# A change to a kernel

A Trainium2 kernel in raw Bass. Each change is traced through the code before it is run; then its result is given, and at the end why.

## The inputs

The reference program's inputs, by name, type and shape:

~~~text
x: float32 [8, 512, 512]
ctx_1024: float32 [8, 120, 512]
mask_Bx1xSxS2_ik1: int32 [8, 1, 512, 120]
L0_xattn_wq: float32 [512, 512]
L0_xattn_bq: float32 [512]
L0_xattn_wk: float32 [512, 512]
L0_xattn_bk: float32 [512]
L0_xattn_wv: float32 [512, 512]
L0_xattn_bv: float32 [512]
L0_xattn_wo: float32 [512, 512]
L0_xattn_bo: float32 [512]
L0_ffn_w1: float32 [2048, 512]
L0_ffn_b1: float32 [2048]
L0_ffn_w2: float32 [512, 2048]
L0_ffn_b2: float32 [512]
~~~

## The kernel

This version passes the check below. Parts that the changes do not touch are left out, as marked.

~~~python
from contextlib import ExitStack
import concourse.bass as bass
from concourse import mybir
ALU = mybir.AluOpType
ACT = mybir.ActivationFunctionType
F32 = mybir.dt.float32
F32R = mybir.dt.float32r
BF16 = mybir.dt.bfloat16
I32 = mybir.dt.int32
U8 = mybir.dt.uint8
AX_X = mybir.AxisListType.X
P = 128
# ... lines 13 to 19 left out
MAGIC = 12582912.0
def xattn_bitffn_kernel(nc, x, ctx_in, mask, wq, bq, wk, bk, wv, bv, wo, bo, w1, b1, w2, b2, out):
    NB, S, D = x.shape
    S2 = ctx_in.shape[1]
    F = w1.shape[0]
    HD = 32
    HG = P // HD
    G = D // P
    T = S // P
    KD = D // P
    KF = F // P
    U = G * T
    CH = 512
    FC = F // CH
    GK = HG * S2
    SCALE = float(HD) ** -0.5
    assert S == CH and D == CH and GK <= CH and T == G and FC == 4 and KF == 16 and NB > 2
# ... lines 37 to 40 left out
    UP0, GELU0, SQ0, ABS0, QH0, HF0, DOWN0, YOUT0 = 14, 17, 18, 18, 19, 21, 22, 24
    XR = 6
    QR = 6
    TURNS, PROJ, MASK_AT, HIDE_AT, X_AT, CTX_AT, STATS_AT, LN1_AT = {}, {2: ("v", 0, 0)}, {}, {}, {}, {}, {}, {}
    for b in range(1, NB):
# ... lines 46 to 54 left out
        for u, (kind, k) in turns.items():
            TURNS[base + u] = (kind, b, k)
        for u, (kind, g) in proj.items():
            PROJ[base + u] = (kind, b, g)
        MASK_AT[base + 9] = b
        HIDE_AT[base + 11] = b
        for i in range(2):
            STATS_AT[base + stats[i]] = (b, (2 * i, 2 * i + 1))
            LN1_AT.setdefault(base + norm[i], []).append((b, i))
        if b + 1 < NB:
            X_AT[base + (10 if b == 1 else 6)] = b + 1
            CTX_AT[base + 11] = b + 1
# ... lines 67 to 83 stand in the diff
    Y = [("x", 0, 0), ("k", 0, 0)]
    for n in range(NU):
# ... lines 86 to 98 stand in the diff
        k = tile_at(n, DOWN0)
        if k is not None:
            Y.append(("d", k, 0))
    AJ += [("w", NT - 2, 0), ("o", NT - 1, 0), ("w", NT - 1, 0)]
    Y.append(("d", NT - 5, 0))
    YT_N = {use: i for i, use in enumerate(YT)}
    AJ_N = {use: i for i, use in enumerate(AJ)}
    Y_N = {use: i for i, use in enumerate(Y)}
    YT_ACT = {use: i for i, use in enumerate(use for use in YT if use[0] != "k")}
    AJ_ACT = {use: i for i, use in enumerate(use for use in AJ if use[0] in ("q", "k", "o"))}
    with ExitStack() as stack:
        def sb(name, shape, dt=F32):
            return stack.enter_context(nc.sbuf_tensor(name, shape, dt))
# ... lines 112 to 115 left out
        ident = sb("ident", [P, P])
# ... lines 117 to 120 left out
        bv_row = sb("bv_row", [S2, D])
        bo_row = sb("bo_row", [P, D])
        b1_row = sb("b1_row", [P, F])
        b2_row = sb("b2_row", [P, D])
        wq_h = sb("wq_h", [P, KD, D], F32R)
        wq_l = sb("wq_l", [P, KD, D], F32R)
        wo_h = sb("wo_h", [P, KD, D], F32R)
        wo_l = sb("wo_l", [P, KD, D], F32R)
        wk_s = sb("wk_s", [P, KD, D])
        wv_s = sb("wv_s", [P, KD, D])
        w1T = sb("w1T", [P, KD, F], BF16)
        w2T = sb("w2T", [P, KF, D], BF16)
        w_abs = sb("w_abs", [P, 2, 4])
        w_mean = sb("w_mean", [P, 2])
        w_inv = sb("w_inv", [P, 2])
        w_deq = sb("w_deq", [P, 2])
        xn = sb("xn", [P, T, D])
        xnT_h = sb("xnT_h", [P, KD, S], F32R)
        xnT_l = sb("xnT_l", [P, KD, S], F32R)
        ctx_k = sb("ctx_k", [P, D])
# ... lines 141 to 144 left out
        v_s = sb("v_s", [S2, 2, D])
# ... lines 146 to 157 left out
        x2 = sb("x2", [P, XR, D])
        yw = sb("yw", [P, 2, D])
        bn2 = sb("bn2", [P, T, 6])
        mv2 = sb("mv2", [P, T, 2])
        yq = sb("yq", [P, 6, T])
        y_deq = sb("y_deq", [P, 8])
# ... lines 164 to 169 stand in the diff
        q_hT = sb("q_hT", [P, 2, KF, P], BF16)
        ones = q_xT[:, 0, 0:2].rearrange("p k q -> p (k q)").bitcast(F32)
        mask0_in = yw[:].rearrange("p a d -> p (a d)").bitcast(I32)[:, 0:T * S2].rearrange("p (t c) -> p t c", t=T)
        stage = x2[:, 0:T].rearrange("p t d -> p (t d)")
        q_h_tail = xn[:, 0:2].rearrange("p t d -> p (t d)").bitcast(BF16)
        sq_tail = xn[:, 2:4].rearrange("p t d -> p (t d)").bitcast(BF16)
        ps_s = [psum(f"ps_s{i}", [P, CH]) for i in range(HG)]
        ps_t = psum("ps_t", [P, CH])
        ps_a = psum("ps_a", [P, CH])
        ps_z = psum("ps_z", [P, CH])
# ... lines 180 to 186 stand in the diff
            xres_ready x2_ready ln2_part ln2_stats y_sub y_abs y_scales y_magic qx_ready y_math ydeq_ready x2b2_ready
            z_full z_evac gelu_done sq_done h_abs h_scales h_magic qh_ready h_rms hdeq_ready y_full y_evac last_magic qh_last""".split()
        names += [f"piece{p}_in" for p in range(8)] + [f"first{t}_in" for t in range(T)]
        names += [f"res{i}_in" for i in range(XR)] + [f"out{i}" for i in range(XR)]
        names += [f"qxT{i}_in" for i in range(3)] + [f"qhT{i}_in" for i in range(2)]
        s = {n: sem(n) for n in names}
        def wait(eng, name, count):
            if count > 0:
                eng.wait_ge(s[name], count)
        x_v = x.rearrange("b (t p) d -> b p t d", p=P)
        xt_v = x.rearrange("b (t p) d -> b t p d", p=P)
        mask_v = mask.rearrange("b o (t p) k -> (b o) p t k", p=P)
        out_v = out.rearrange("b (t p) d -> b t p d", p=P)
        w1_v = w1.rearrange("(j c p) d -> j p c d", p=P, c=KF // 4)
# ... lines 201 to 207 stand in the diff
        def y_bank(k):
            return ps_t if k >= NT - 4 and k % 2 == 0 else ps_y
        def rounded(k):
            return q_h_tail if k >= NT - 4 and k % 2 else q_h[:]
        def z_bank(j):
            return (ps_z, ps_s[0], ps_s[1])[(j - Z0) % 3] if j > Z0 else ps_z
        def turn_bank(use):
            i = YT_N[use]
            return (ps_t, ps_y, ps_z, ps_s[1], ps_s[2], ps_y)[i] if i < FIRST else ps_y
        def q_bank(a, g):
# ... lines 218 to 227 stand in the diff
            def load_piece(p):
                m, j = divmod(p, 4)
                if m == 0:
                    dst, src = piece_buf[p].rearrange("p (c d) -> p c d", d=D), w1_v[j]
                else:
                    dst, src = piece_buf[p], w2_v[j]
                sp.dma_start(dst, src).then_inc(s[f"piece{p}_in"], 16)
# ... lines 235 to 241 stand in the diff
                wait(sp, "qx_ready", k + 1)
                wait(sp, "z_full", FC * (k - 2))
                sp.dma_start_transpose(q_xT[:, k % 3], q_x[:, k % 2]).then_inc(s[f"qxT{k % 3}_in"], 16)
            def turn_h(k):
                if k == NT - 1:
                    sp.wait_ge(s["qh_last"], 1)
# ... lines 248 to 253 stand in the diff
                wait(sp, "y_evac", k + 1)
                sp.dma_start(out_v[b, t], x2[:, x2_at(k)]).then_inc(s[f"out{x2_at(k)}"], 16)
            def slot(n):
# ... lines 257 to 266 stand in the diff
                    store(k)
                k = tile_at(n, RX0)
                if k is not None:
                    turn_x(k)
                k = tile_at(n, LOAD0)
                if k is not None:
                    load_residual(k)
                k = tile_at(n, QH0)
                if k is not None:
                    turn_h(k)
                if n in MASK_AT:
                    b = MASK_AT[n]
                    wait(sp, "turn_full", YT_N[("k", b, 0)] + 1)
                    sp.dma_start(mask_in, mask_v[b]).then_inc(s["mask_in"], 16)
                if n in X_AT:
                    b = X_AT[n]
                    wait(sp, "turn_full", YT_N[("x", b - 1, 3)] + 1)
                    sp.dma_start(xn[:], x_v[b]).then_inc(s["x_in"], 16)
                if n in CTX_AT:
                    b = CTX_AT[n]
                    wait(sp, "hidden_ready", b)
                    sp.dma_start(ctx_s, ctx_in[b]).then_inc(s["ctx_in"], 16)
            for t in range(T):
                sp.dma_start(xn[:, t], xt_v[0, t]).then_inc(s[f"first{t}_in"], 16)
            sp.dma_start(ctx_s, ctx_in[0]).then_inc(s["ctx_in"], 16)
            sp.dma_start(stage.rearrange("p (k n) -> p k n", k=KD), wq.rearrange("(k p) n -> p k n", p=P)
                         ).then_inc(s["wq_in"], 16)
            sp.dma_start(wk_s[:], wk.rearrange("(k p) n -> p k n", p=P)).then_inc(s["wk_in"], 16)
            sp.dma_start(mask0_in, mask_v[0]).then_inc(s["mask_in"], 16)
            for p in range(4):
                load_piece(p)
            sp.dma_start(wv_s[:], wv.rearrange("(k p) n -> p k n", p=P)).then_inc(s["wv_in"], 16)
            wait(sp, "turn_full", YT_N[("x", 0, 3)] + 1)
            sp.dma_start(xn[:], x_v[1]).then_inc(s["x_in"], 16)
            wait(sp, "turn_full", YT_N[("k", 0, 0)] + 1)
            sp.dma_start(ctx_s, ctx_in[1]).then_inc(s["ctx_in"], 16)
            sp.wait_ge(s["wq_split"], 1)
            sp.dma_start(stage.rearrange("p (k n) -> p k n", k=KD), wo.rearrange("(k p) n -> p k n", p=P)
# ... lines 305 to 310 stand in the diff
            for n in range(NU):
                slot(n)
            turn_x(29)
            store(26)
            turn_x(30)
# ... lines 316 to 324 left out
            for i in range(XR):
                wait(sp, f"out{i}", 16 * len(range((i - 4) % XR, NT, XR)))
        @block.tensor
        def _(pe):
            def wait_free(use):
                kind, a, k = use
                if kind == "x":
                    wait(pe, "xT_low", KD * a + k + 1)
                elif kind == "k":
                    wait(pe, "keyT_ready", a + 1)
# ... lines 335 to 341 stand in the diff
                if YT_N[use] >= FIRST or use[0] == "k":
                    wait_free(Y[Y_N[use] - 1])
                return turn_bank(use)
            def a_bank(use):
                i = AJ_N[use]
                if i >= 1:
                    kind, a, g = AJ[i - 1]
                    if kind == "w":
                        wait(pe, "x2_ready", a + 1)
                    elif kind == "o":
# ... lines 352 to 357 stand in the diff
            def product3(bank, k, kinds):
                for i, (w, m) in enumerate(kinds):
                    last = nc.tensor.matmul(bank, w, m, start=(k == 0 and i == 0), stop=(k == KD - 1 and i == 2))
                return last
            def turn_xn(a, k):
                bank = turn_free(("x", a, k))
                wait(pe, "xn_ready", T * (a + 1))
                for t in range(T):
                    last = nc.tensor.transpose(bank[:, t * P:(t + 1) * P], xn[:, t, k * P:(k + 1) * P], ident[:])
                last.then_inc(s["turn_full"], 1)
            def turn_ctx(a):
                bank = turn_free(("c", a, 0))
                wait(pe, "ctx_in", 16 * (a + 1))
                for k in range(KD):
                    last = nc.tensor.transpose(bank[:, k * S2:(k + 1) * S2], ctx_s[:, k * P:(k + 1) * P],
                                               ident[0:S2, 0:S2])
                last.then_inc(s["turn_full"], 1)
            def turn_keys(a):
                bank = turn_free(("k", a, 0))
                wait(pe, "a_evac", AJ_ACT[("k", a, 0)] + 1)
                for g in range(G):
                    last = nc.tensor.transpose(bank[:, g * S2:(g + 1) * S2], ctx_s[:, g * P:(g + 1) * P],
                                               ident[0:S2, 0:S2])
                last.then_inc(s["turn_full"], 1)
            def project_ctx(a, what, w):
                bank = k_bank(a) if what == "k" and a == 0 else a_bank((what, a, 0))
                wait(pe, "turn_evac", YT_ACT[("c", a, 0)] + 1)
                for k in range(KD):
                    last = nc.tensor.matmul(bank[0:S2, :], ctxT[:, k], w[:, k], start=(k == 0), stop=(k == KD - 1))
                last.then_inc(s["a_full"], 1)
            def project_q(a, g):
                bank = q_bank(a, g) if a == 0 else a_bank(("q", a, g))
                if g == 0:
                    wait(pe, "xT_low", KD * (a + 1))
                for k in range(KD):
                    wh, wl = wq_h[:, k, g * P:(g + 1) * P], wq_l[:, k, g * P:(g + 1) * P]
                    last = product3(bank[:], k, ((wh, xnT_h[:, k]), (wh, xnT_l[:, k]), (wl, xnT_h[:, k])))
                last.then_inc(s["a_full"], 1)
            def scores(k):
# ... lines 397 to 401 left out
                for g in range(G):
                    for i in range(HG):
                        rows = slice(i * HD, (i + 1) * HD)
                        last = nc.tensor.matmul(ps_s[i][:, g * S2:(g + 1) * S2], qT[rows, k % QR, g],
                                                keyT[rows, a % 2, g], start=True, stop=True)
                last.then_inc(s["sc_full"], 1)
            def turn_probs(n):
# ... lines 409 to 412 left out
                for g in range(G):
                    last = nc.tensor.transpose(ps_t[0:S2, g * P:(g + 1) * P], prob[:, n % 3, g * S2:(g + 1) * S2],
                                               ident[:])
                last.then_inc(s["p_full"], 1)
            def attend(k):
                a = k // T
                bank = a_bank(("o", k, 0))
                wait(pe, "v_ready", a + 1)
                wait(pe, "p_evac", G * k + HG)
                for g in range(G):
                    for i in range(HG):
                        h = g * HG + i
                        last = nc.tensor.matmul(bank[i * HD:(i + 1) * HD, g * P:(g + 1) * P],
                                                v_s[:, a % 2, h * HD:(h + 1) * HD], probT[0:S2, i, g],
                                                start=True, stop=True)
                last.then_inc(s["a_full"], 1)
            def project_out(k):
                bank = a_bank(("w", k, 0))
                if k == 0:
                    pe.wait_ge(s["wo_split"], 1)
                for g in range(KD):
                    oh, ol = oT_h[:, k % 2, g], oT_l[:, k % 2, g]
                    last = product3(bank[:], g, ((oh, wo_h[:, g]), (oh, wo_l[:, g]), (ol, wo_h[:, g])))
                last.then_inc(s["a_full"], 1)
# ... lines 437 to 443 stand in the diff
                else:
                    wait(pe, "z_evac", j - 2)
                    if j <= Z0 + 2:
                        pe.wait_ge(s["exp_done"], NU)
                if c == 0:
                    wait(pe, f"qxT{k % 3}_in", 16 * (k // 3 + 1))
                bank = z_bank(j)
                for i in range(KD):
                    last = nc.tensor.matmul(bank[:], q_xT[:, k % 3, i], w1T[:, i, c * CH:(c + 1) * CH],
                                            start=(i == 0), stop=(i == KD - 1))
                last.then_inc(s["z_full"], 1)
# ... lines 455 to 461 stand in the diff
                        wait(pe, "p_evac", NU)
                        wait(pe, "y_evac", k - 1)
                    wait(pe, f"qhT{k % 2}_in", 16 * (k // 2 + 1))
                for f in range(8 * half, 8 * half + 8):
# ... lines 466 to 491 stand in the diff
                k = tile_at(n, ATT0)
# ... lines 493 to 501 stand in the diff
                    scores(n // G)
                if n in PROJ:
                    kind, b, g = PROJ[n]
                    if kind == "q":
                        project_q(b, g)
                    else:
                        if kind == "v" and b == 0:
                            pe.wait_ge(s["wv_in"], 16)
                        project_ctx(b, kind, wk_s if kind == "k" else wv_s)
# ... lines 511 to 518 stand in the diff
                        turn_xn(b, k)
                    elif kind == "c":
                        turn_ctx(b)
                    else:
                        turn_keys(b)
                for half in range(2):
                    k = tile_at(n, DOWN0 + half)
                    if k is not None:
                        ffn_down(k, half)
            def keep_busy(times):
                for _ in range(times):
                    nc.tensor.transpose(ps_s[0][:, 0:P], ident[:], ident[:])
            def first_q(w, m, i):
                for k in range(KD):
                    last = nc.tensor.matmul(ps_a[:], w[:, k, 0:P], m[:, k], start=(i == 0 and k == 0),
                                            stop=(i == 2 and k == KD - 1))
                return last
# ... lines 536 to 544 left out
            pe.wait_ge(s["xT_low"], KD)
            first_q(wq_h, xnT_l, 1)
            pe.wait_ge(s["wk_in"], 16)
            project_ctx(0, "k", wk_s)
            pe.wait_ge(s["wq_split"], 1)
            first_q(wq_l, xnT_h, 2).then_inc(s["a_full"], 1)
# ... lines 551 to 557 stand in the diff
            ffn_up(28, 2)
            ffn_up(28, 3)
            project_out(30)
            turn_probs(NU - 2)
            ffn_up(29, 0)
# ... lines 563 to 578 left out
        def _(act):
            def evac_turn(use):
                kind, a, k = use
                wait(act, "turn_full", YT_N[use] + 1)
                bank = turn_bank(use)
                if kind == "x":
                    nc.scalar.copy(xnT_h[:, k], bank[:]).then_inc(s["turn_evac"], 1)
                else:
                    nc.scalar.copy(ctxT[:], bank[:, 0:KD * S2].rearrange("p (k c) -> p k c", k=KD)
                                   ).then_inc(s["turn_evac"], 1)
            def evac_probs(n):
                k, i = divmod(n, G)
                if i == 0 and k > 0:
                    wait(act, "a_full", AJ_N[("o", k - 1, 0)] + 1)
# ... lines 593 to 595 left out
            def evac_q(a, g):
                wait(act, "a_full", AJ_N[("q", a, g)] + 1)
                first = T * a % QR
                whole = min(T, QR - first)
                last = nc.scalar.activation(qT[:, first:first + whole, g],
                                            q_bank(a, g)[:, 0:whole * P].rearrange("p (t q) -> p t q", q=P),
                                            ACT.Identity, bias=bq_col[:, g:g + 1], scale=SCALE)
                if whole < T:
                    last = nc.scalar.activation(qT[:, 0:T - whole, g],
                                                ps_a[:, whole * P:CH].rearrange("p (t q) -> p t q", q=P),
                                                ACT.Identity, bias=bq_col[:, g:g + 1], scale=SCALE)
                last.then_inc(s["a_evac"], 1)
            def evac_o(k):
                wait(act, "a_full", AJ_N[("o", k, 0)] + 1)
                nc.scalar.copy(oT_h[:, k % 2], ps_a[:].rearrange("p (g q) -> p g q", g=G)).then_inc(s["a_evac"], 1)
            def evac_keys(a):
                wait(act, "a_full", AJ_N[("k", a, 0)] + 1)
                nc.scalar.copy(ctx_s, k_bank(a)[0:S2, :]).then_inc(s["a_evac"], 1)
            def exps(n):
                wait(act, "sc_max", n + 1)
                wait(act, "p_full", n - 2)
                for g in range(G):
                    last = nc.scalar.activation(prob[:, n % 3, g * S2:(g + 1) * S2],
                                                ps_s[n % HG][:, g * S2:(g + 1) * S2], ACT.Exp,
                                                bias=nmax[:, n % 4, g:g + 1], accum_out=psums[:, n % 4, g:g + 1])
                last.then_inc(s["exp_done"], 1)
            def gelu(k):
                wait(act, "z_evac", FC * (k + 1))
                nc.scalar.activation(hid[:, k % 2], hid[:, k % 2], ACT.Gelu).then_inc(s["gelu_done"], 1)
            def square_h(k):
# ... lines 626 to 628 left out
                elif k > 0:
                    wait(act, f"qhT{(k - 1) % 2}_in", 16 * ((k - 1) // 2 + 1))
                nc.scalar.activation(sq_tail if k >= NT - 4 else q_h[:], hid[:, k % 2], ACT.Square, accum_out=hs[:, 0, k % T:k % T + 1]
                                     ).then_inc(s["sq_done"], 1)
            def sum_abs(p):
                act.wait_ge(s[f"piece{p}_in"], 16)
                wait(act, "abs_act", SUM_ACT.index(p))
# ... lines 636 to 653 stand in the diff
                    evac_q(*PROJ[n - 1][1:])
                if n - 1 in TURNS and TURNS[n - 1][0] != "k":
                    evac_turn(TURNS[n - 1])
                if n > 0:
                    exps(n - 1)
                k = tile_at(n, ATT0)
                if k is not None:
# ... lines 661 to 668 stand in the diff
                if n in PROJ and PROJ[n][0] == "k" and n % G == 2:
                    evac_keys(PROJ[n][1])
                if n in PROJ and PROJ[n][0] == "q" and n % G == 2:
                    evac_q(*PROJ[n][1:])
                k = tile_at(n, SQ0)
                if k is not None:
# ... lines 675 to 678 left out
                if k is not None:
# ... lines 680 to 707 left out
        def _(dve):
            v = nc.vector
            def xT_low(a, k):
                wait(dve, "turn_evac", YT_ACT[("x", a, k)] + 1)
                v.tensor_tensor(xnT_l[:, k], turn_bank(("x", a, k))[:], xnT_h[:, k].bitcast(F32), ALU.subtract
                                ).then_inc(s["xT_low"], 1)
            def oT_low(k):
                wait(dve, "a_evac", AJ_ACT[("o", k, 0)] + 1)
                v.tensor_tensor(oT_l[:, k % 2], ps_a[:].rearrange("p (g q) -> p g q", g=G),
                                oT_h[:, k % 2].bitcast(F32), ALU.subtract).then_inc(s["oT_low"], 1)
            def add_bv(a):
                if a == 0:
                    dve.wait_ge(s["bv_in"], 16)
                wait(dve, "a_full", AJ_N[("v", a, 0)] + 1)
                v.tensor_tensor(v_s[:, a % 2], ps_a[0:S2, :], bv_row[:], ALU.add).then_inc(s["v_ready"], 1)
            def add_bk(a):
                wait(dve, "turn_full", YT_N[("k", a, 0)] + 1)
                v.tensor_tensor(keyT[:, a % 2],
                                turn_bank(("k", a, 0))[:, 0:G * S2].rearrange("p (g c) -> p g c", g=G),
                                bk_col[:].unsqueeze(2).to_broadcast([P, G, S2]), ALU.add
                                ).then_inc(s["keyT_ready"], 1)
            def ln1_stats(a, t):
                if a == 0:
                    dve.wait_ge(s[f"first{t}_in"], 16)
# ... lines 732 to 739 left out
            def softmax_max(n):
                k, i = divmod(n, G)
# ... lines 742 to 748 left out
                v.tensor_reduce(out=nmax[:, n % 4], in_=sc, op=ALU.max, axis=AX_X, negate=True
# ... lines 750 to 753 left out
            def residual(k):
                wait(dve, "xres_ready", k + 1)
                wait(dve, "a_full", AJ_N[("w", k, 0)] + 1)
                v.tensor_tensor(x2[:, x2_at(k)], ps_a[:], x2[:, x2_at(k)], ALU.add).then_inc(s["x2_ready"], 1)
# ... lines 758 to 763 left out
            def ln2_scales(k):
# ... lines 765 to 770 left out
                v.tensor_reduce(out=yq[:, 0, t:t + 1], in_=yw[:, k % 2], op=ALU.max, axis=AX_X,
                                apply_absolute_value=True).then_inc(s["y_abs"], 1)
                wait(dve, "y_abs", k + 1)
                v.tensor_scalar(yq[:, 1, t:t + 1], yq[:, 0, t:t + 1], Y_FLOOR, 1.0 / QMAX, ALU.max, ALU.mult
                                ).then_inc(s["y_scales"], 1)
# ... lines 776 to 781 stand in the diff
                wait(dve, "z_full", FC * k + c + 1)
                v.scalar_tensor_tensor(hid[:, k % 2, c * CH:(c + 1) * CH], z_bank(FC * k + c)[:],
                                       y_deq[:, k % 8:k % 8 + 1], b1_row[:, c * CH:(c + 1) * CH], ALU.mult, ALU.add
                                       ).then_inc(s["z_evac"], 1)
            def h_scale(k):
                t = k % T
                wait(dve, "gelu_done", k + 1)
                v.tensor_reduce(out=hs[:, 3, t:t + 1], in_=hid[:, k % 2], op=ALU.max, axis=AX_X,
                                apply_absolute_value=True).then_inc(s["h_abs"], 1)
                wait(dve, "h_abs", k + 1)
                v.tensor_scalar(hs[:, 4, t:t + 1], hs[:, 3, t:t + 1], H_FLOOR, 1.0 / QMAX, ALU.max, ALU.mult
# ... lines 793 to 795 left out
            def evac_down(k):
# ... lines 797 to 799 left out
                v.scalar_tensor_tensor(x2[:, x2_at(k)], y_bank(k)[:], h_deq[:, k % T:k % T + 1], x2[:, x2_at(k)], ALU.mult,
                                       ALU.add).then_inc(s["y_evac"], 1)
            def round_last(k):
                t = k % T
                wait(dve, "h_scales", 2 * k + 2)
                wait(dve, "sq_done", k + 1)
                v.tensor_scalar(hid[:, k % 2], hid[:, k % 2], hs[:, 5, t:t + 1], MAGIC, ALU.mult, ALU.add
                                ).then_inc(s["last_magic"], 1)
# ... lines 808 to 816 stand in the diff
                                ).then_inc(s["w_stats"], 1)
                dve.wait_ge(s["w_stats"], 4 * m + 2)
                v.reciprocal(w_inv[:, m:m + 1], w_mean[:, m:m + 1]).then_inc(s["w_stats"], 1)
                v.tensor_scalar(w_deq[:, m:m + 1], w_mean[:, m:m + 1], 1.0 / QMAX, None, ALU.mult
                                ).then_inc(s["w_stats"], 1)
                dve.wait_ge(s["w_stats"], 4 * m + 4)
            def sum_abs(p):
                dve.wait_ge(s[f"piece{p}_in"], 16)
# ... lines 825 to 843 stand in the diff
                    src = ps_y[:].rearrange("p (c d) -> p c d", c=4)
                v.tensor_scalar(dst, src, -MAGIC, None, ALU.add).then_inc(s["wT_dve"], 1)
            def slot(n):
                k = tile_at(n, RES0)
                if k is not None:
# ... lines 849 to 852 left out
                if k is not None and (n in PROJ or n not in TURNS):
                    oT_low(k)
                k = tile_at(n, YOUT0)
                if k is not None:
                    evac_down(k)
# ... lines 858 to 865 stand in the diff
                    add_bk(TURNS[n - 1][1])
                if n % G:
# ... lines 868 to 883 stand in the diff
                                    ALU.subtract).then_inc(s["wo_split"], 1)
                if n in SUM_DVE_AT:
                    sum_abs(SUM_DVE_AT[n])
                k = tile_at(n, ABS0)
                if k is not None:
                    h_scale(k)
                k = tile_at(n, LN20)
                if k is not None:
                    ln2_stats(k)
                k = tile_at(n, SC20)
                if k is not None:
# ... lines 895 to 904 left out
            for half in range(2):
                dve.wait_ge(s["ln1_math"], 3 * half + 3)
                for t in (2 * half, 2 * half + 1):
                    v.tensor_scalar(xn[:, t], xn[:, t], ln1[:, 2, t:t + 1], ln1[:, 1, t:t + 1], ALU.add, ALU.mult
                                    ).then_inc(s["xn_ready"], 1)
            dve.wait_ge(s["bias_col_in"], 32)
            v.tensor_scalar(bq_col[:], bq_col[:], SCALE, None, ALU.mult).then_inc(s["bias_ready"], 1)
            for k in range(KD):
                xT_low(0, k)
            dve.wait_ge(s["wq_high"], 1)
            v.tensor_tensor(wq_l[:], stage.rearrange("p (k n) -> p k n", k=KD), wq_h[:].bitcast(F32), ALU.subtract
                            ).then_inc(s["wq_split"], 1)
            hide(0, mask0_in)
# ... lines 918 to 924 stand in the diff
                slot(n)
            evac_down(26)
            oT_low(30)
            invert_sums(NU - 2)
            evac_up(28, 2)
# ... lines 930 to 958 left out
        def _(pool):
            gp = nc.gpsimd
            def ln1_factors(a, lo, hi, done):
                wait(pool, "ln1_stats", T * a + hi)
                gp.tensor_scalar(ln1[:, 0, lo:hi], mv1[:, lo:hi, 1], LN_EPS, 1.0, ALU.add, ALU.mult
# ... lines 964 to 967 left out
                gp.tensor_scalar(ln1[:, 2, lo:hi], mv1[:, lo:hi, 0], -1.0, 0.0, ALU.mult, ALU.add
                                 ).then_inc(s["ln1_math"], 1)
                wait(pool, "ln1_math", done + 3)
            def ln1_apply(tiles):
                for t in tiles:
                    gp.tensor_scalar(xn[:, t], xn[:, t], ln1[:, 2, t:t + 1], ln1[:, 1, t:t + 1], ALU.add, ALU.mult
                                     ).then_inc(s["xn_ready"], 1)
            def add_bo(k):
                wait(pool, f"res{x2_at(k)}_in", 16 * (k // XR + 1))
                gp.tensor_tensor(x2[:, x2_at(k)], x2[:, x2_at(k)], bo_row[:], ALU.add).then_inc(s["xres_ready"], 1)
            def round_x(k):
                t = k % T
                wait(pool, "y_scales", 2 * k + 2)
                gp.tensor_scalar(yw[:, k % 2], yw[:, k % 2], yq[:, 2, t:t + 1], MAGIC, ALU.mult, ALU.add
                                 ).then_inc(s["y_magic"], 1)
                wait(pool, "y_magic", k + 1)
                if k >= 2:
                    wait(pool, f"qxT{(k - 2) % 3}_in", 16 * ((k - 2) // 3 + 1))
                gp.tensor_scalar(q_x[:, k % 2], yw[:, k % 2], 1.0, -MAGIC, ALU.mult, ALU.add
                                 ).then_inc(s["qx_ready"], 1)
            def y_factor(k):
                t = k % T
                wait(pool, "ln2_stats", k + 1)
                gp.tensor_scalar(yq[:, 3, t:t + 1], mv2[:, t, 1:2], 1.0 + RMS_EPS, RMS_EPS * LN_EPS, ALU.mult, ALU.add
# ... lines 992 to 996 left out
                gp.tensor_tensor(yq[:, 5, t:t + 1], yq[:, 4, t:t + 1], yq[:, 0, t:t + 1], ALU.mult
                                 ).then_inc(s["y_math"], 1)
                wait(pool, "y_math", 3 * k + 3)
                gp.tensor_scalar(y_deq[:, k % 8:k % 8 + 1], yq[:, 5, t:t + 1], QUANT_FLOOR, w_deq[:, 0:1], ALU.max,
                                 ALU.mult).then_inc(s["ydeq_ready"], 1)
            def add_b2(k):
                wait(pool, "y_sub", k + 1)
                gp.tensor_tensor(x2[:, x2_at(k)], x2[:, x2_at(k)], b2_row[:], ALU.add).then_inc(s["x2b2_ready"], 1)
            def normalize(n):
                wait(pool, "inv_ready", n + 1)
                pr = prob[:, n % 3].rearrange("p (h c) -> p h c", h=HG)
                gp.tensor_tensor(pr, pr, pinv[:, n % 4].unsqueeze(2).to_broadcast([P, HG, S2]), ALU.mult
                                 ).then_inc(s["prob_ready"], 1)
            def round_h(k):
# ... lines 1011 to 1013 left out
                gp.tensor_scalar(hid[:, k % 2], hid[:, k % 2], hs[:, 5, t:t + 1], MAGIC, ALU.mult, ALU.add
                                 ).then_inc(s["h_magic"], 1)
                wait(pool, "h_magic", k + 1)
                if k == NT - 4:
                    wait(pool, f"qhT{(k - 1) % 2}_in", 16 * ((k - 1) // 2 + 1))
                if k > NT - 4:
                    wait(pool, f"qhT{k % 2}_in", 16 * (k // 2))
                gp.tensor_scalar(rounded(k), hid[:, k % 2], 1.0, -MAGIC, ALU.mult, ALU.add).then_inc(s["qh_ready"], 1)
            def h_factor(k):
# ... lines 1023 to 1026 left out
                gp.tensor_scalar(hs[:, 1, t:t + 1], hs[:, 0, t:t + 1], 1.0 / F, RMS_EPS, ALU.mult, ALU.add
# ... lines 1028 to 1030 left out
                                 ).then_inc(s["h_rms"], 1)
                wait(pool, "h_rms", 3 * k + 2)
                gp.tensor_tensor(hs[:, 6, t:t + 1], hs[:, 3, t:t + 1], hs[:, 2, t:t + 1], ALU.mult
                                 ).then_inc(s["h_rms"], 1)
                wait(pool, "h_rms", 3 * k + 3)
# ... lines 1036 to 1050 stand in the diff
                k = tile_at(n, QH0)
                if k is not None:
                    round_h(k)
                k = tile_at(n, RX0)
                if k is not None:
                    round_x(k)
                    y_factor(k)
# ... lines 1058 to 1065 stand in the diff
                k = tile_at(n, BO0)
                if k is not None:
                    if k == 0:
                        pool.wait_ge(s["bias_in"], 48)
                    add_bo(k)
                for b, half in LN1_AT.get(n, ()):
# ... lines 1072 to 1074 left out
            gp.memset(ident[:], 0.0).then_inc(s["consts_pool"], 1)
            pool.wait_ge(s["consts_pool"], 1)
            gp.affine_select(out=ident[:], in_=ident[:], compare_op=ALU.not_equal, fill=1.0, base=0,
                             pattern=[[-1, P]], channel_multiplier=1).then_inc(s["consts_pool"], 1)
            gp.memset(neg_half[:], -0.5).then_inc(s["consts_pool"], 1)
            gp.memset(ones, 1.0).then_inc(s["consts_pool"], 1)
# ... lines 1081 to 1084 left out
            gp.tensor_copy(wq_h[:], stage.rearrange("p (k n) -> p k n", k=KD)).then_inc(s["wq_high"], 1)
            round_piece(0)
# ... lines 1087 to 1110 left out
def kernel(**inputs):
# ... lines 1112 to 1117 left out
    for name in _INS:
        a = _np.ascontiguousarray(inputs[name])
        arrays[f"in_{name}_dram"] = a
        args.append(nc.dram_tensor(f"in_{name}_dram", a.shape, _mybir.dt.from_np(a.dtype), kind="ExternalInput").ap())
    for i, (shape, dtype) in enumerate(_OUTS):
        dt = _mybir.dt.from_np(_np.dtype(dtype))
        args.append(nc.dram_tensor(f"out_{i}_dram", shape, dt, kind="ExternalOutput").ap())
# ... lines 1125 to 1127 left out
~~~

## The check

Each version is built for the chip and then run in the instruction-level simulator with its race detector on. The run must end, and the outputs must be finite and agree with the reference within bounds. A version can fail by a data race, a semaphore race, a deadlock, NaN or inf, wrong values, a read of memory that it has not written, or a refusal by the build. The simulator fills memory that was never written with NaN and refuses most reads of bytes that still belong to an earlier tile. The race detector takes semaphore waits and drains, with what follows from them, as order. Queue order serves between TensorE's matmuls and transposes, except in the row-tile case below; on another engine it does not order a compute instruction's write after an earlier compute instruction's read, whatever the distance. It also counts as data races, when nothing orders them, two engines on one PSUM bank and 32-partition quadrant, reads included; two matmuls from different row tiles of one tiling mode into one bank and quadrant; and two Pool instructions in which different Q7 cores both read or both write the same 16 partitions, the cores being counted from each operand's start partition. A wait on an engine's compute instruction covers its earlier compute instructions. Most reads of SBUF or PSUM bytes last written under another tensor's name are refused, padding included.

## Change 1, to the kernel above

~~~diff
--- before.py
+++ after.py
@@ -67,17 +67,15 @@
     def tile_at(n, first):
         k, r = divmod(n - first, FC)
         return k if r == 0 and 0 <= k < NT else None
-    TURN = (0, 1, 2, 3, 5, 6, 7, 4)
-    TURN_AT = (1, 2, 4, 5, 9, 10, 12, 13)
-    ROUND_DVE_AT = {0: 1, 8: 6}
-    ROUND_POOL_AT = {1: (2,), 3: (3,), 7: (5,), 9: (7,), 11: (4,)}
-    ROUND_DVE = (1, 6)
-    ROUND_POOL = (0, 2, 3, 5, 7, 4)
+    ROUND = (0, 1, 2, 3, 5, 7, 4, 6)
+    ROUND_AT = {0: 1, 2: 2, 4: 3, 8: 5, 10: 7, 12: 4, 14: 6}
+    QUARTERS = [(p, q) for p in ROUND for q in range(4)]
+    QUARTER_AT = {2 + i: (2 * i, 2 * i + 1) for i in range(12)}
+    QUARTER_AT.update({14 + i: (24 + i,) for i in range(8)})
     SUM_ACT = (0, 2, 4, 6)
     SUM_ACT_AT = {2: 4, 4: 6}
     SUM_DVE_AT = {3: 5, 5: 7}
     TOTAL_AT = 6
-    SCALES_AT = 6
     YT = [("c", 0, 0), ("x", 0, 0), ("x", 0, 1), ("x", 0, 2), ("x", 0, 3), ("k", 0, 0)]
     FIRST = len(YT)
     AJ = [("k", 0, 0)] + [("q", 0, g) for g in range(G)]
@@ -86,13 +84,15 @@
         k = tile_at(n, ATT0)
         if k is not None:
             AJ.append(("o", k, 0))
+        if n == TOTAL_AT:
+            AJ.append(("t", 1, 0))
         if n in PROJ:
             AJ.append(PROJ[n])
         k = tile_at(n, WO0)
         if k is not None:
             AJ.append(("w", k, 0))
-        if n in TURN_AT:
-            Y += [("m", TURN_AT.index(n), 1), ("m", TURN_AT.index(n), 3)]
+        if n in QUARTER_AT:
+            Y.append(("m", QUARTER_AT[n][-1], 0))
         if n in TURNS:
             YT.append(TURNS[n])
             Y.append(TURNS[n])
@@ -164,6 +164,7 @@
         q_x = sb("q_x", [P, 2, D], BF16)
         q_xT = sb("q_xT", [P, 3, KD, P], BF16)
         hid = sb("hid", [P, 2, F])
+        piece6 = sb("piece6", [P, F])
         hs = sb("hs", [P, 7, T])
         h_deq = sb("h_deq", [P, T])
         q_h = sb("q_h", [P, F], BF16)
@@ -180,7 +181,7 @@
         ps_y = psum("ps_y", [P, CH])
         names = """wq_in wk_in wv_in wo_in wq_high wq_split wo_high wo_split bias_in bv_in
             bias_col_in x_in ctx_in mask_in consts_pool consts_dve bias_ready
-            abs_act abs_dve w_sum w_stats w_round_dve w_round_pool w_ready_dve w_ready_pool wT_full wT_act wT_dve
+            abs_act abs_dve w_sum w_stats w_magic w_rounded wT_full wT_act wT_dve
             ln1_part ln1_stats ln1_math xn_ready hidden_ready
             p_full p_evac turn_full turn_evac xT_low keyT_ready a_full a_evac v_ready oT_low
             sc_full sc_masked sc_max exp_done inv_ready prob_ready
@@ -201,7 +202,11 @@
         w2_v = w2.rearrange("(j p) f -> j p f", p=P)
         raw2 = [w2T[:, 8 * i:8 * i + 8].rearrange("p k d -> p (k d)").bitcast(F32) for i in range(2)]
         raw_h = q_hT[:].rearrange("p a k q -> p (a k q)").bitcast(F32)
-        piece_buf = (hid[:, 0], hid[:, 1], raw2[0], raw2[1], raw_h, stage, hid[:, 0], hid[:, 1])
+        piece_buf = (hid[:, 0], hid[:, 1], raw2[0], raw2[1], raw_h, stage, piece6[:], hid[:, 0])
+        def quarter_bank(i):
+            return ps_z if i < 24 and i % 2 == 0 else ps_y
+        def turned(p):
+            return QUARTERS.index((p, 3)) + 1
         def x2_at(k):
             return (k + 4) % XR
         Z0 = NU - UP0
@@ -218,10 +223,6 @@
             return (ps_a, ps_s[3], ps_s[1], ps_s[2])[g] if a == 0 else ps_a
         def k_bank(a):
             return ps_t if a == 0 else ps_a
-        def ready(p):
-            if p in ROUND_DVE:
-                return "w_ready_dve", ROUND_DVE.index(p) + 1
-            return "w_ready_pool", ROUND_POOL.index(p) + 1
         block = stack.enter_context(nc.Block())
         @block.sync
         def _(sp):
@@ -235,7 +236,7 @@
             def load_residual(k):
                 b, t = divmod(k, T)
                 if k == 2:
-                    sp.wait_ge(s["wT_full"], 4 * (TURN.index(5) + 1))
+                    sp.wait_ge(s["wT_full"], turned(5))
                 wait(sp, f"out{x2_at(k)}", 16 * (k // XR))
                 sp.dma_start(x2[:, x2_at(k)], xt_v[b, t]).then_inc(s[f"res{x2_at(k)}_in"], 16)
             def turn_x(k):
@@ -248,6 +249,8 @@
                 else:
                     wait(sp, "qh_ready", k + 1)
                 wait(sp, "y_full", k - 1)
+                if k == 0:
+                    sp.wait_ge(s["wT_full"], turned(4))
                 sp.dma_start_transpose(q_hT[:, k % 2], rounded(k)).then_inc(s[f"qhT{k % 2}_in"], 16)
             def store(k):
                 b, t = divmod(k, T)
@@ -257,10 +260,8 @@
                 if n == 2:
                     sp.wait_ge(s["wo_split"], 1)
                     load_piece(5)
-                    sp.wait_ge(s["wT_full"], 4)
-                    load_piece(6)
                 if n == 3:
-                    sp.wait_ge(s["wT_full"], 8)
+                    sp.wait_ge(s["wT_full"], turned(0))
                     load_piece(7)
                 k = tile_at(n, YOUT0)
                 if k is not None:
@@ -305,6 +306,7 @@
                          ).then_inc(s["wo_in"], 16)
             sp.dma_start(bv_row[:], bv.rearrange("(a d) -> a d", a=1).to_broadcast([S2, D])).then_inc(s["bv_in"], 16)
             load_piece(4)
+            load_piece(6)
             for v, dst in ((bo, bo_row), (b1, b1_row), (b2, b2_row)):
                 sp.dma_start(dst[:], v.rearrange("(a d) -> a d", a=1).to_broadcast([P, v.shape[0]])
                              ).then_inc(s["bias_in"], 16)
@@ -335,7 +337,7 @@
                 elif kind == "c":
                     wait(pe, "turn_evac", YT_ACT[use] + 1)
                 elif kind == "m":
-                    wait(pe, "wT_dve", 2 * a + k // 2 + 1)
+                    wait(pe, "wT_dve", a // 2 + 1 if a < 24 else a - 11)
                 else:
                     wait(pe, "y_evac", a + 1)
             def turn_free(use):
@@ -352,6 +354,8 @@
                         wait(pe, "oT_low", a + 1)
                     elif kind == "v":
                         wait(pe, "v_ready", a + 1)
+                    elif kind == "t":
+                        pe.wait_ge(s["w_stats"], 5)
                     else:
                         wait(pe, "a_evac", AJ_ACT[AJ[i - 1]] + 1)
                 return ps_a
@@ -437,7 +441,7 @@
             def ffn_up(k, c):
                 j = FC * k + c
                 if j == 0:
-                    pe.wait_ge(s["wT_act"], 16)
+                    pe.wait_ge(s["wT_act"], 12)
                     pe.wait_ge(s["wT_dve"], 8)
                 if j <= Z0:
                     wait(pe, "z_evac", j)
@@ -455,7 +459,7 @@
             def ffn_down(k, half):
                 if half == 0:
                     if k == 0:
-                        pe.wait_ge(s["wT_dve"], 16)
+                        pe.wait_ge(s["wT_dve"], 20)
                     if k < NT - 4:
                         wait_free(Y[Y_N[("d", k, 0)] - 1])
                     else:
@@ -466,26 +470,23 @@
                     last = nc.tensor.matmul(y_bank(k)[:], q_hT[:, k % 2, f], w2T[:, f], start=(f == 0), stop=(f == KF - 1))
                 if half == 1:
                     last.then_inc(s["y_full"], 1)
-            def total_weights(m):
+            def total_weights(m, bank, signal):
                 pe.wait_ge(s["abs_act"], 2 * (m + 1))
                 pe.wait_ge(s["abs_dve"], 2 * (m + 1))
-                wait(pe, "xT_low", 2)
-                wait(pe, "wT_act", 8 * m)
-                nc.tensor.matmul(ps_z[:, 0:4], ones, w_abs[:, m], start=True, stop=True).then_inc(s["w_sum"], 1)
-            def turn_piece(j, quarters):
-                p = TURN[j]
-                wait(pe, *ready(p))
-                for q in quarters:
-                    if q % 2 == 0:
-                        wait(pe, "wT_act", 2 * j + q // 2)
-                        bank = ps_z
-                    else:
-                        wait_free(Y[Y_N[("m", j, q)] - 1])
-                        bank = ps_y
-                    for c in range(4):
-                        col = c * D + q * P if p < 4 else (4 * q + c) * P
-                        last = nc.tensor.transpose(bank[:, c * P:(c + 1) * P], piece_buf[p][:, col:col + P], ident[:])
-                    last.then_inc(s["wT_full"], 1)
+                nc.tensor.matmul(bank[:, 0:4], ones, w_abs[:, m], start=True, stop=True).then_inc(s[signal], 1)
+            def turn_quarter(i):
+                p, q = QUARTERS[i]
+                wait(pe, "w_rounded", ROUND.index(p) + 1)
+                if quarter_bank(i) is ps_z:
+                    pe.wait_ge(s["w_stats"], 1)
+                    wait(pe, "wT_act", i // 2)
+                else:
+                    wait_free(Y[Y_N[("m", i, 0)] - 1])
+                for c in range(4):
+                    col = c * D + q * P if p < 4 else (4 * q + c) * P
+                    last = nc.tensor.transpose(quarter_bank(i)[:, c * P:(c + 1) * P], piece_buf[p][:, col:col + P],
+                                               ident[:])
+                last.then_inc(s["wT_full"], 1)
             def slot(n):
                 if n >= LAG:
                     turn_probs(n - LAG)
@@ -493,9 +494,9 @@
                 if k is not None:
                     attend(k)
                 if n == TOTAL_AT:
-                    total_weights(1)
-                if n in TURN_AT:
-                    turn_piece(TURN_AT.index(n), (0, 1))
+                    total_weights(1, a_bank(("t", 1, 0)), "a_full")
+                for i in QUARTER_AT.get(n, ()):
+                    turn_quarter(i)
                 if n >= UP0:
                     ffn_up((n - UP0) // FC, (n - UP0) % FC)
                 if n % G == 0:
@@ -511,8 +512,6 @@
                 k = tile_at(n, WO0)
                 if k is not None:
                     project_out(k)
-                if n in TURN_AT:
-                    turn_piece(TURN_AT.index(n), (2, 3))
                 if n in TURNS:
                     kind, b, k = TURNS[n]
                     if kind == "x":
@@ -551,7 +550,8 @@
             turn_keys(0)
             for g in range(1, G):
                 project_q(0, g)
-            total_weights(0)
+            wait(pe, "xT_low", 2)
+            total_weights(0, ps_z, "w_sum")
             for n in range(NU):
                 slot(n)
             turn_probs(NU - 3)
@@ -636,18 +636,17 @@
                 m, j = divmod(p, 4)
                 nc.scalar.activation(q_h[:], piece_buf[p], ACT.Abs, accum_out=w_abs[:, m, j:j + 1]
                                      ).then_inc(s["abs_act"], 1)
-            def evac_piece(j, q):
-                m, r = divmod(TURN[j], 4)
-                act.wait_ge(s["wT_full"], 4 * j + q + 1)
-                if m == 0:
+            def evac_quarter(i):
+                p, q = QUARTERS[i]
+                r = p % 4
+                act.wait_ge(s["wT_full"], i + 1)
+                if p < 4:
                     dst, src = w1T[:, q, r * CH:(r + 1) * CH], ps_z[:]
                 else:
                     dst = w2T[:, 4 * q:4 * q + 4, r * P:(r + 1) * P]
                     src = ps_z[:].rearrange("p (c d) -> p c d", c=4)
                 nc.scalar.activation(dst, src, ACT.Copy, bias=-MAGIC).then_inc(s["wT_act"], 1)
             def slot(n):
-                if n - 1 in TURN_AT:
-                    evac_piece(TURN_AT.index(n - 1), 2)
                 if n - 1 in PROJ and PROJ[n - 1][0] == "k" and n % G != 3:
                     evac_keys(PROJ[n - 1][1])
                 if n - 1 in PROJ and PROJ[n - 1][0] == "q" and n % G != 3:
@@ -661,8 +660,8 @@
                     evac_o(k)
                 if n >= LAG:
                     evac_probs(n - LAG)
-                if n in TURN_AT:
-                    evac_piece(TURN_AT.index(n), 0)
+                if n in QUARTER_AT and n < UP0:
+                    evac_quarter(QUARTER_AT[n][0])
                 if n == 1:
                     act.wait_ge(s["wo_in"], 16)
                     nc.scalar.copy(wo_h[:], stage.rearrange("p (k n) -> p k n", k=KD)).then_inc(s["wo_high"], 1)
@@ -776,6 +775,8 @@
                 wait(dve, "y_scales", 2 * k + 1)
                 v.reciprocal(yq[:, 2, t:t + 1], yq[:, 1, t:t + 1]).then_inc(s["y_scales"], 1)
             def evac_up(k, c):
+                if k == 0 and c == 0:
+                    dve.wait_ge(s["wT_full"], turned(7))
                 if c == 0:
                     wait(dve, "qh_ready", k - 1)
                     wait(dve, "ydeq_ready", k + 1)
@@ -808,9 +809,12 @@
                 wait(dve, "last_magic", 1)
                 wait(dve, f"qhT{k % 2}_in", 16 * (k // 2))
                 v.tensor_scalar(rounded(k), hid[:, k % 2], -MAGIC, None, ALU.add).then_inc(s["qh_last"], 1)
-            def weight_scales(m):
-                dve.wait_ge(s["w_sum"], m + 1)
-                v.tensor_reduce(out=w_mean[:, m:m + 1], in_=ps_z[:, 0:4], op=ALU.add, axis=AX_X
+            def weight_scales(m, bank):
+                if m == 0:
+                    dve.wait_ge(s["w_sum"], 1)
+                else:
+                    wait(dve, "a_full", AJ_N[("t", 1, 0)] + 1)
+                v.tensor_reduce(out=w_mean[:, m:m + 1], in_=bank[:, 0:4], op=ALU.add, axis=AX_X
                                 ).then_inc(s["w_stats"], 1)
                 dve.wait_ge(s["w_stats"], 4 * m + 1)
                 v.tensor_scalar(w_mean[:, m:m + 1], w_mean[:, m:m + 1], 1.0 / (D * F), QUANT_FLOOR, ALU.mult, ALU.max
@@ -825,19 +829,11 @@
                 m, j = divmod(p, 4)
                 v.tensor_reduce(out=w_abs[:, m, j:j + 1], in_=piece_buf[p], op=ALU.add, axis=AX_X,
                                 apply_absolute_value=True).then_inc(s["abs_dve"], 1)
-            def round_piece(p):
-                m, i = p // 4, ROUND_DVE.index(p)
-                piece = piece_buf[p]
-                dve.wait_ge(s[f"piece{p}_in"], 16)
-                v.tensor_scalar(piece, piece, w_inv[:, m:m + 1], MAGIC, ALU.mult, ALU.add
-                                ).then_inc(s["w_round_dve"], 1)
-                dve.wait_ge(s["w_round_dve"], i + 1)
-                v.tensor_scalar(piece, piece, MAGIC + 1.0, MAGIC - 1.0, ALU.min, ALU.max
-                                ).then_inc(s["w_ready_dve"], 1)
-            def evac_piece(j, q):
-                m, r = divmod(TURN[j], 4)
-                dve.wait_ge(s["wT_full"], 4 * j + q + 1)
-                if m == 0:
+            def evac_quarter(i):
+                p, q = QUARTERS[i]
+                r = p % 4
+                dve.wait_ge(s["wT_full"], i + 1)
+                if p < 4:
                     dst, src = w1T[:, q, r * CH:(r + 1) * CH], ps_y[:]
                 else:
                     dst = w2T[:, 4 * q:4 * q + 4, r * P:(r + 1) * P]
@@ -858,8 +854,6 @@
                 k = tile_at(n, LOW0)
                 if k is not None and n not in PROJ and n in TURNS:
                     oT_low(k)
-                if n - 1 in TURN_AT:
-                    evac_piece(TURN_AT.index(n - 1), 3)
                 if n - 1 in PROJ and PROJ[n - 1][0] == "v":
                     add_bv(PROJ[n - 1][1])
                 if n - 1 in TURNS and TURNS[n - 1][0] == "k":
@@ -868,16 +862,14 @@
                     softmax_max(n)
                 if n - 1 in TURNS and TURNS[n - 1][0] == "x":
                     xT_low(*TURNS[n - 1][1:])
-                if n == SCALES_AT:
-                    weight_scales(1)
+                if n == TOTAL_AT:
+                    weight_scales(1, ps_a)
                 if n >= UP0:
                     evac_up((n - UP0) // FC, (n - UP0) % FC)
-                if n in TURN_AT:
-                    evac_piece(TURN_AT.index(n), 1)
+                if n in QUARTER_AT:
+                    evac_quarter(QUARTER_AT[n][-1])
                 if n % G == 0:
                     softmax_max(n)
-                if n in ROUND_DVE_AT:
-                    round_piece(ROUND_DVE_AT[n])
                 if n == 1:
                     dve.wait_ge(s["wo_high"], 1)
                     v.tensor_tensor(wo_l[:], stage.rearrange("p (k n) -> p k n", k=KD), wo_h[:].bitcast(F32),
@@ -918,7 +910,7 @@
             sum_abs(1)
             add_bk(0)
             sum_abs(3)
-            weight_scales(0)
+            weight_scales(0, ps_z)
             for n in range(NU):
                 if n == UP0:
                     dve.wait_ge(s["bias_in"], 48)
@@ -1036,15 +1028,15 @@
                 gp.tensor_scalar(h_deq[:, t:t + 1], hs[:, 6, t:t + 1], QUANT_FLOOR, w_deq[:, 1:2], ALU.max, ALU.mult
                                  ).then_inc(s["hdeq_ready"], 1)
             def round_piece(p):
-                m, i = p // 4, ROUND_POOL.index(p)
+                m, i = p // 4, ROUND.index(p)
                 piece = piece_buf[p]
                 pool.wait_ge(s["w_stats"], 4 * m + 4)
                 pool.wait_ge(s[f"piece{p}_in"], 16)
                 gp.tensor_scalar(piece, piece, w_inv[:, m:m + 1], MAGIC, ALU.mult, ALU.add
-                                 ).then_inc(s["w_round_pool"], 1)
-                pool.wait_ge(s["w_round_pool"], i + 1)
+                                 ).then_inc(s["w_magic"], 1)
+                pool.wait_ge(s["w_magic"], i + 1)
                 gp.tensor_scalar(piece, piece, MAGIC + 1.0, MAGIC - 1.0, ALU.min, ALU.max
-                                 ).then_inc(s["w_ready_pool"], 1)
+                                 ).then_inc(s["w_rounded"], 1)
             def slot(n):
                 if n > 1:
                     normalize(n - 2)
@@ -1058,8 +1050,8 @@
                 k = tile_at(n, HF0)
                 if k is not None:
                     h_factor(k)
-                for p in ROUND_POOL_AT.get(n, ()):
-                    round_piece(p)
+                if n in ROUND_AT:
+                    round_piece(ROUND_AT[n])
                 k = tile_at(n, B20)
                 if k is not None:
                     add_b2(k)
~~~

### Trace

1. Hunks in order.
- Schedule: `ROUND`, `ROUND_AT`, `QUARTERS`, `QUARTER_AT` replace the TURN and ROUND tables; `SCALES_AT` goes.
- `AJ` gains `("t", 1, 0)`; `Y` gets one `"m"` entry per quarter slot.
- SBUF: new `piece6 = sb("piece6", [P, F])`.
- Semaphores: `w_magic` and `w_rounded` replace the four round/ready names.
- `piece_buf`: piece 6 moves to `piece6`, piece 7 to `hid[:, 0]`.
- SP: new `turned(p)` waits; `load_piece(6)` moves to the prologue.
- PE: `wait_free`, `a_bank`, `ffn_up` and `ffn_down` counts; `total_weights` takes a bank; `turn_quarter`.
- ACT and DVE: `evac_quarter`. DVE: `weight_scales(m, bank)`, a wait in `evac_up`. Pool: all rounding.

2. Quarter indices. `QUARTERS` has 32 entries, in piece order 0,1,2,3,5,7,4,6. Slots 2..13 take pairs (0,1) to (22,23); slots 14..21 take 24..31 singly. Even i below 24 goes to ps_z, the rest to ps_y. ACT therefore posts 12 `wT_act`; DVE posts 12 plus 8, which is 20 `wT_dve`. `ffn_down` waits 20, which matches.

3. Is ps_y freed with the right count? `a // 2 + 1 if a < 24 else a - 11`: a=1 gives 1, a=23 gives 12, a=24 gives 13, a=31 gives 20. DVE increments in that order. `Y` appends the quarter before the turn, and PE's slot issues the quarter before the turn. The order agrees.

4. Is ps_z freed? i=0 waits `w_stats` 1, after the reduction of ps_z; i=2 waits `wT_act` 1; i=22 waits 11. Then `ffn_up` at j=0 waits `wT_act` 12, so no ACT read is left. Its `wT_dve` 8 together with 8 of the 12 ACT evacuations covers quarters 0..15, the whole of w1T.

5. Bank ps_a for the second total. `a_bank(("t", 1, 0))` waits for the preceding `AJ` user; the matmul increments `a_full`; DVE waits `AJ_N[("t", 1, 0)] + 1`. The following user waits `w_stats` 5, posted by the reduction of m=1, since m=0 posts exactly four. In `slot`, attend, total, then PROJ is also the `AJ` order. If an "o" precedes it, `oT_low` stands in DVE's slot ahead of `weight_scales(1, ps_a)`. The inputs are `abs_act` 4 from ACT slots 2 and 4, and `abs_dve` 4 from DVE slots 3 and 5. No cycle shows.

6. Pool against PE. Piece 0 is rounded in the prologue for slot 2; piece 1 at Pool slot 0 for PE slot 4; piece 2 at slot 2 for 6; piece 3 at 4 for 8; piece 5 at 8 for 10; piece 7 at 10 for 12; piece 4 at 12 for 14; piece 6 at 14 for 18. `w_rounded` thresholds 1..8 follow `ROUND`. Rounding m=1 waits `w_stats` 8, posted in DVE slot 6, before Pool slot 8. Each rounding covers all 128 partitions, so each Q7 core keeps its own rows, and `w_magic` separates the two passes.

7. Reuse of buffers. Piece 7 enters `hid[:, 0]` after `turned(0)` = 4, reached in PE slot 3; PE needs no later SP item for quarters 0..3. `evac_up(0, 0)` writes hid[:, 0] after `turned(7)` = 24, issued in slot 13. That also covers piece 1 in hid[:, 1]. `turn_h(0)` in SP slot 19 waits `turned(4)` = 28, issued in PE slot 17. x2 slot 0 is refilled at k=2 after `turned(5)` = 20, in PE slot 11. The value of `LOAD0` is left out; SP may stand until that slot, but the printed PE work through slot 11 shows no need of a later load. Pieces 2 and 3 lie in w2T; quarter 16, its first overwrite, waits `wT_full` 17, so quarters 8..15 are read.

8. Is there room for `piece6`? F = KF * P = 2048, so it takes 8192 bytes per partition. The Trainium skill's SBUF page gives 224 KiB active and about 208 KiB usable after the DMA-descriptor scratch: 212992 bytes.
- ident 512, bv/bo/b2 rows 6144, b1_row 8192: 14848.
- wq and wo splits 32768: 47616; wk_s, wv_s 16384: 64000.
- w1T, w2T 32768: 96768.
- xn 8192, xnT pair 16384, ctx_k 2048, v_s 4096: 127488.
- x2 12288, yw 4096, q_x 2048, q_xT 3072: 148992.
- hid 16384, q_h 4096, q_hT 8192: 177664 before the change, 185856 after it.

9. Buffers whose declarations are left out but whose extents show in use. `oT_h[:, k % 2, g]` and `oT_l` hold 2*4*128 words each, and `bitcast(F32)`, whose view must match ps_a's element count in `oT_low`, at least fixes oT_h at 4 bytes: 8192 together, giving 194048. `probT[0:S2, i, g]` has 4*4*128 elements and multiplies the F32 v_s; at 4 bytes it is 8192, giving 202240. `qT[:, k % QR, g]` has 6*4*128; at 4 bytes 12288, giving 214528. Unused rows save nothing, because a free-dimension byte is reserved on every partition.

10. To that come prob, keyT, ctxT, the mask and the small statistics, which depend on S2. Without `piece6` the figure is 206336 plus those. With it, 214528 is already 1536 over. The dtypes of qT and probT and any aliasing among them are on unseen lines, so the total is an inference. The earlier aliasing of raw pieces into w2T, q_hT and x2, and the odd depths QR = 6 and XR = 6, agree with a nearly full partition.

11. Remaining operands. ACT's `Copy` with bias from ps_z into bf16 SBUF, DVE's evacuation of ps_y, and Pool's in-place `tensor_scalar` on SBUF are legal, and no Pool operand lies in PSUM. piece6 is written by `load_piece(6)`, and both its sum and its rounding wait `piece6_in`.

12. Weighing. The synchronisation closes in every place traced; the nearest to a fault is the `evac_up` overwrite of piece 7, closed by `turned(7)`. The allocation of 8 KiB more does not close: the sum passes the usable size, and allocation precedes any execution. The forecast is a refusal for lack of SBUF space, with doubt left by the unseen declarations.

Verdict before the run: the build refuses it (chance of passing: 32 in 100).

### Result

The version passed the check.

## Why change 1 passed

A near version deadlocked:

~~~text
DeadlockException: Deadlock detected!
simulate(): machine quiescent with 19 timeline(s) still parked — deadlock:
  core 0 I-5243: parked on SemWait { wait: SyncWait { sync_type: semaphore, id: 137, ant_name: Some("a_full"), wait_mode: sem_ge_imm, wait_value: Some(10), wait_reg: None }, receive_overhead_ns: 8 }
  core 0 I-6768: parked on SemWait { wait: SyncWait { sync_type: semaphore, id: 137, ant_name: Some("a_full"), wait_mode: sem_ge_imm, wait_value: Some(9), wait_reg: None }, receive_overhead_ns: 7 }
[cut]
~~~

From that version to this one:

~~~diff
--- before.py
+++ after.py
@@ -471,8 +471,8 @@
                 if half == 1:
                     last.then_inc(s["y_full"], 1)
-            def total_weights(m, bank):
+            def total_weights(m, bank, signal):
                 pe.wait_ge(s["abs_act"], 2 * (m + 1))
                 pe.wait_ge(s["abs_dve"], 2 * (m + 1))
-                nc.tensor.matmul(bank[:, 0:4], ones, w_abs[:, m], start=True, stop=True).then_inc(s["w_sum"], 1)
+                nc.tensor.matmul(bank[:, 0:4], ones, w_abs[:, m], start=True, stop=True).then_inc(s[signal], 1)
             def turn_quarter(i):
                 p, q = QUARTERS[i]
@@ -495,5 +495,5 @@
                     attend(k)
                 if n == TOTAL_AT:
-                    total_weights(1, a_bank(("t", 1, 0)))
+                    total_weights(1, a_bank(("t", 1, 0)), "a_full")
                 for i in QUARTER_AT.get(n, ()):
                     turn_quarter(i)
@@ -552,5 +552,5 @@
                 project_q(0, g)
             wait(pe, "xT_low", 2)
-            total_weights(0, ps_z)
+            total_weights(0, ps_z, "w_sum")
             for n in range(NU):
                 slot(n)
@@ -811,5 +811,8 @@
                 v.tensor_scalar(rounded(k), hid[:, k % 2], -MAGIC, None, ALU.add).then_inc(s["qh_last"], 1)
             def weight_scales(m, bank):
-                dve.wait_ge(s["w_sum"], m + 1)
+                if m == 0:
+                    dve.wait_ge(s["w_sum"], 1)
+                else:
+                    wait(dve, "a_full", AJ_N[("t", 1, 0)] + 1)
                 v.tensor_reduce(out=w_mean[:, m:m + 1], in_=bank[:, 0:4], op=ALU.add, axis=AX_X
                                 ).then_inc(s["w_stats"], 1)
~~~

The easiest place to break was the ps_a count. `AJ.append(("t", 1, 0))` puts the second total in the list from which `AJ_N` is built, so every later consumer waits `a_full` for `AJ_N[...] + 1`. That holds only if every entry posts `a_full` once. `total_weights(1, a_bank(("t", 1, 0)), "a_full")` does so through `.then_inc(s[signal], 1)`, and `weight_scales` waits `AJ_N[("t", 1, 0)] + 1`. The bank's next user waits `w_stats` 5, which the reduction of m=1 posts.

The near version ended that matmul with `.then_inc(s["w_sum"], 1)`. The entry kept its place but posted no `a_full`, leaving each later wait one short. A wait for 9 (index 8) then needs the matmul of index 9, which `a_bank` holds until index 8 is evacuated: a cycle. The message shows waits on `a_full` at 9 and 10; which instructions these are is not printed, so naming their engines would be a guess. The rule comes from the code, and the message agrees. The first total stays on `w_sum` and has no entry in `AJ`.

The quarter counts also close: 12 `wT_act`, 20 `wT_dve`.

On a chip. No chip run of this version is shown, and a pass in the simulator leaves that open.

The trace in hindsight. Steps 10 and 12 went wrong. Step 9 priced qT and probT "at 4 bytes", assuming dtype and separate storage without a declaration; step 10 called its total an inference, and step 12 still made it the verdict. The additions are right (185856 for the listed declarations, 214528 with the assumed ones), though step 8 leaves out the small printed tensors, `w_abs` to `h_deq`, which take 440 bytes and do not depend on S2 as step 10 has it; but the 1536 bytes over rest on that assumption and on the limit that step 8 took. The declarations that step 8 lists leave 27136 bytes under 212992, and all the printed ones 26696. The printed code also issues its DMAs from SP, while the 16 KiB scratch that step 8 subtracted is the SWDGE ring carveout; 214528 is below the full 224 KiB. Whether smaller tensors or a larger limit made the room, the run does not show. The build accepted `piece6`, so the feared fault is absent.

Step 5 quoted the right lines and checked the total's own wait, the bank's next user and the order. It did not say that the new `AJ` entry raises every later `a_full` threshold, so that the increment is owed to all of them. Steps 2 to 4, 6 and 7 recount correctly.

To carry over. When an entry joins a list whose indices serve as semaphore thresholds, check that its instruction posts that same semaphore exactly once, because every later wait counts on it. Do not forecast an SBUF refusal from a total whose excess rests on assumed dtypes and an assumed limit.
